# Extra TensorE passes in the drain of the edge loops, between output transposes, and between node-update batches

A Trainium2 kernel in raw Bass, reviewed for correctness before it was run.

## The reference

~~~python
import numpy as np
import jax
import jax.numpy as jnp
def _softmax(x, axis=-1):
    return jax.nn.softmax(x, axis=axis)
def _gelu(x):
    return jax.nn.gelu(x, approximate=True)
def _silu(x):
    return jax.nn.silu(x)
def _sigmoid(x):
    return jax.nn.sigmoid(x)
def _layernorm(x, axis=-1, eps=1e-05):
    m = jnp.mean(x, axis=axis, keepdims=True)
    v = jnp.var(x, axis=axis, keepdims=True)
    return (x - m) / jnp.sqrt(v + eps)
def _scatter_add(tgt, idx, src, axis=0):
    return tgt.at[idx].add(src)
def _segment_sum(src, seg, n):
    return jax.ops.segment_sum(src, seg, n)
kernel_name = 'mk_gnn_preln_d2_gnn_r8_92948c'
def setup_inputs(seed: int=0):
    np.random.seed(seed)
    _w = jnp.asarray
    def _rec_inputs():
        import jax
        import jax.numpy as jnp
        _gk = jax.random.key(seed)
        x = -0.0009044 + 1 * jax.random.normal(jax.random.fold_in(_gk, 1), (12500, 32), jnp.float32)
        src = jax.random.randint(jax.random.fold_in(_gk, 2), (400000,), 0, 12500, jnp.int32)
        dst = jnp.minimum((12500 * jax.random.uniform(jax.random.fold_in(_gk, 3), (400000,)) ** 2.0).astype(jnp.int32), 99999)
        _o = jnp.argsort(dst, stable=True)
        src = src[_o]
        dst = dst[_o]
        edge_attr_16 = 0.000196303 + 1.00016 * jax.random.normal(jax.random.fold_in(_gk, 12), (400000, 16), jnp.float32)
        edge_attr_32 = -9.77346e-05 + 0.999888 * jax.random.normal(jax.random.fold_in(_gk, 13), (400000, 32), jnp.float32)
        return (x, src, dst, edge_attr_16, edge_attr_32)
    x, src, dst, edge_attr_16, edge_attr_32 = _rec_inputs()
    def _L0_gnn_setup():
        import jax, jax.numpy as jnp
        import numpy as np
        N = 6250
        E = 200000
        DN = 32
        DE = 16
        DI = DN + DE
        DH = 2 * DI
        def _linear_params(key, fan_in, fan_out, dtype=jnp.float32):
            k1, k2 = jax.random.split(key)
            bound = 1.0 / np.sqrt(fan_in)
            w = jax.random.uniform(k1, (fan_in, fan_out), dtype, -bound, bound)
            b = jax.random.uniform(k2, (fan_out,), dtype, -bound, bound)
            return (w, b)
        key = jax.random.key(seed)
        ks = jax.random.split(key, 7)
        x = jax.random.normal(ks[0], (N, DN), dtype=jnp.float32)
        edge_index = jax.random.randint(ks[1], (2, E), 0, N, dtype=jnp.int64)
        edge_attr = jax.random.normal(ks[2], (E, DE), dtype=jnp.float32)
        w1a, b1a = _linear_params(ks[3], DI, DH)
        w1b, b1b = _linear_params(ks[4], DH, DH)
        w2a, b2a = _linear_params(ks[5], DN + DH, DI)
        w2b, b2b = _linear_params(ks[6], DI, DN)
        return {'x': x, 'edge_index': edge_index, 'edge_attr': edge_attr, 'w1a': w1a, 'b1a': b1a, 'w1b': w1b, 'b1b': b1b, 'w2a': w2a, 'b2a': b2a, 'w2b': w2b, 'b2b': b2b}
    _L0_gnn_all = _L0_gnn_setup()
    _L0_gnn_in = {k: v for k, v in _L0_gnn_all.items() if k in ('w1a', 'b1a', 'w1b', 'b1b', 'w2a', 'b2a', 'w2b', 'b2b')}
    del _L0_gnn_all
    def _L1_gnn_setup():
        import jax, jax.numpy as jnp
        import numpy as np
        N_NODES = 6250
        N_EDGES = 200000
        D_FEAT = 32
        key = jax.random.key(seed)
        k1, k2, k3, k4 = jax.random.split(key, 4)
        node_feat = jax.random.normal(k1, (N_NODES, D_FEAT), dtype=jnp.float32)
        edge_feat = jax.random.normal(k2, (N_EDGES, D_FEAT), dtype=jnp.float32)
        eps = jnp.zeros((1,), dtype=jnp.float32)
        src = jax.random.randint(k3, (N_EDGES,), 0, N_NODES, dtype=jnp.int64)
        dst = jax.random.randint(k4, (N_EDGES,), 0, N_NODES, dtype=jnp.int64)
        return {'node_feat': node_feat, 'edge_feat': edge_feat, 'eps': eps, 'src': src, 'dst': dst}
    _L1_gnn_all = _L1_gnn_setup()
    _L1_gnn_in = {k: v for k, v in _L1_gnn_all.items() if k in ('eps',)}
    del _L1_gnn_all
    return {'x': x, 'src': src, 'dst': dst, 'edge_attr_16': edge_attr_16, 'edge_attr_32': edge_attr_32, 'L0_gnn_w1a': _L0_gnn_in['w1a'], 'L0_gnn_b1a': _L0_gnn_in['b1a'], 'L0_gnn_w1b': _L0_gnn_in['w1b'], 'L0_gnn_b1b': _L0_gnn_in['b1b'], 'L0_gnn_w2a': _L0_gnn_in['w2a'], 'L0_gnn_b2a': _L0_gnn_in['b2a'], 'L0_gnn_w2b': _L0_gnn_in['w2b'], 'L0_gnn_b2b': _L0_gnn_in['b2b'], 'L1_gnn_eps': _L1_gnn_in['eps']}
def reference(x, src, dst, edge_attr_16, edge_attr_32, L0_gnn_w1a, L0_gnn_b1a, L0_gnn_w1b, L0_gnn_b1b, L0_gnn_w2a, L0_gnn_b2a, L0_gnn_w2b, L0_gnn_b2b, L1_gnn_eps):
    import jax
    import jax.numpy as jnp
    def _L0_gnn_ref(x, edge_index, edge_attr, w1a, b1a, w1b, b1b, w2a, b2a, w2b, b2b):
        import jax, jax.numpy as jnp
        import numpy as np
        N = 6250
        E = 200000
        DN = 32
        DE = 16
        DI = DN + DE
        DH = 2 * DI
        def _linear_params(key, fan_in, fan_out, dtype=jnp.float32):
            k1, k2 = jax.random.split(key)
            bound = 1.0 / np.sqrt(fan_in)
            w = jax.random.uniform(k1, (fan_in, fan_out), dtype, -bound, bound)
            b = jax.random.uniform(k2, (fan_out,), dtype, -bound, bound)
            return (w, b)
        row = edge_index[0]
        col = edge_index[1]
        h = jnp.concatenate([x[row], edge_attr], axis=1)
        h = jnp.maximum(h @ w1a + b1a, 0.0)
        h = h @ w1b + b1b
        s = jax.ops.segment_sum(h, col, num_segments=x.shape[0])
        cnt = jax.ops.segment_sum(jnp.ones((col.shape[0],), x.dtype), col, num_segments=x.shape[0])
        agg = s / jnp.maximum(cnt, 1.0)[:, None]
        h2 = jnp.concatenate([x, agg], axis=1)
        h2 = jnp.maximum(h2 @ w2a + b2a, 0.0)
        return h2 @ w2b + b2b
    def _L1_gnn_ref(node_feat, edge_feat, eps, src, dst):
        import jax, jax.numpy as jnp
        import numpy as np
        N_NODES = 6250
        N_EDGES = 200000
        D_FEAT = 32
        m = jax.nn.relu(node_feat[src] + edge_feat)
        neigh = jax.ops.segment_sum(m, dst, num_segments=node_feat.shape[0])
        return (1.0 + eps[0]) * node_feat + neigh
    edge_index = jnp.stack([src, dst])
    h = jnp.maximum(_layernorm(x, axis=-1), 0.0)
    x = x + _L0_gnn_ref(h, edge_index, edge_attr_16, L0_gnn_w1a, L0_gnn_b1a, L0_gnn_w1b, L0_gnn_b1b, L0_gnn_w2a, L0_gnn_b2a, L0_gnn_w2b, L0_gnn_b2b)
    h = jnp.maximum(_layernorm(x, axis=-1), 0.0)
    x = x + _L1_gnn_ref(h, edge_attr_32, L1_gnn_eps, src, dst)
    return x
_drawn_inputs = setup_inputs
def setup_inputs(seed=0):
    import zlib
    import numpy as np
    out = dict(_drawn_inputs(seed))
    spreads = {}
    factors = {'edge_attr_16': 8.0,
     'L0_gnn_w1a': 8.0,
     'L0_gnn_b1a': 33.149,
     'L0_gnn_w1b': 6.31,
     'L0_gnn_b1b': 51.679,
     'L0_gnn_b2a': 30.821,
     'L0_gnn_b2b': 7.765}
    for name, (base, spread) in spreads.items():
        noise = np.random.default_rng([zlib.crc32(name.encode()), seed]).standard_normal(out[name].shape)
        drawn = base * np.exp(spread * noise) if base else spread * noise
        out[name] = jnp.asarray(drawn.astype(out[name].dtype))
    for name, factor in factors.items():
        out[name] = (out[name] * factor).astype(out[name].dtype)
    return out
~~~

## The kernel before

This version passed the check below.

Parts that the change does not touch are left out, as marked.

~~~python
from collections import namedtuple
from contextlib import ExitStack
import concourse.bass as bass
from concourse import mybir
P = 128
WINDOW = 64
WINDOW_BITS = 6
TILES = 5
CHUNK = TILES * P
SLOTS = 5
ROW_PAD = 8
PIECE_BITS = 4
PICK_SLOTS = (0, 1, 2, 3, 4)
LN_EPS = 1e-5
F32 = mybir.dt.float32
F32R = mybir.dt.float32r
I32 = mybir.dt.int32
ALU = mybir.AluOpType
ACT = mybir.ActivationFunctionType
AX = mybir.AxisListType
Pick = namedtuple("Pick", "slot tile row place")
PICK_TABLE = (Pick(0, 4, 0, 0), Pick(1, 4, 1, 1), Pick(2, 4, 2, 2), Pick(3, 4, 3, 3), Pick(3, 3, 4, 5),
              Pick(4, 4, 5, 4))
PICK_ROWS = len(PICK_TABLE)
LAYER_PICKS = (tuple(pick for pick in PICK_TABLE if pick.tile == TILES - 1), PICK_TABLE)
BATCH_SLOTS = ((0, 1), (2, 3), (4,))
BATCH_OF_SLOT = (0, 0, 1, 1, 2)
# ... lines 28 to 31 left out
def since(homes, n):
    count = len(homes)
    for back in range(1, count + 1):
        if homes[(n - back) % count] == homes[n]:
            return back
def gnn_kernel(nc, x, src_cols, src_picks, dst_cols, dst_rows, edge16, edge32, w1a, b1a, w1b_t, b1b,
               w2a, b2a, w2b, b2b, eps, out):
    N, D = x.shape
    EDGE_ROWS = edge16.shape[1]
    D_EDGE = EDGE_ROWS // TILES
    PICK_ROW = P - D
    CHUNKS = edge16.shape[0]
    H1 = b1a.shape[0]
    H2 = b2a.shape[0]
    NP = 125
    BLOCKS = N // NP
    ITERS = CHUNKS // SLOTS
    SUMS = H1 + 1
    H2C = H2 + 1
    R_PAD = 64
    PSUM_COLS = 512
    LN_BLOCKS = 20
    LN_STEPS = BLOCKS // LN_BLOCKS
    GROUP = P // D
    GROUPS = BLOCKS // GROUP
    STEP_GROUPS = LN_BLOCKS // GROUP
    ROW_SLOTS = 4
    BATCH = 4
    BATCHES = BLOCKS // BATCH
    PAIRS = BATCH // 2
    AHEAD = 3
    PIECE = 1 << PIECE_BITS
    PIECES = -(-BLOCKS // PIECE)
    HIGH_BITS = 12
    OUT_BATCH = 10
    OUT_BATCHES = BLOCKS // OUT_BATCH
    OUT_BANKS = 7
    LATE_ENDS = (20, 40, 60, 80, 92, 100)
    PLACES = ITERS * PICK_ROWS
    SUM_COLS = N + 2 * WINDOW
    WIDES = 3
    SPLIT_ROWS = (slice(0, 112), slice(112, NP))
    assert ITERS == NP
    assert NP * BLOCKS == N and ITERS * SLOTS == CHUNKS and LN_BLOCKS * LN_STEPS == BLOCKS
    assert GROUP * GROUPS == BLOCKS and BATCH * BATCHES == BLOCKS and LN_BLOCKS % BATCH == 0
    assert 1 << WINDOW_BITS == WINDOW and ITERS < P and H2C <= R_PAD and BATCH * H2C <= PSUM_COLS
    assert PIECES >= 3 and STEP_GROUPS == SLOTS and LN_STEPS >= 3 and PIECE <= WINDOW
    assert PIECE * D <= PSUM_COLS and EDGE_ROWS < PICK_ROW
    assert all(end % BATCH == 0 for end in LATE_ENDS) and LATE_ENDS[-1] == BLOCKS and PAIRS * NP <= PSUM_COLS and OUT_BATCH * OUT_BATCHES == BLOCKS
    projected_rows = nc.dram_tensor("projected_rows", [N, H1], F32, kind="Internal").ap()
    hidden_rows = nc.dram_tensor("hidden_rows", [N, D], F32, kind="Internal").ap()
    base_rows = nc.dram_tensor("base_rows", [ITERS, ROW_PAD], I32, kind="Internal").ap()
    base_line = nc.dram_tensor("base_line", [ITERS, SLOTS], F32, kind="Internal").ap()
    owner_rows = nc.dram_tensor("owner_rows", [ITERS, PICK_ROWS, P], F32, kind="Internal").ap()
    far_rows = nc.dram_tensor("far_rows", [ITERS, ROW_PAD], I32, kind="Internal").ap()
    with ExitStack() as ctx:
        def sb(name, shape, dt=F32, scope=None):
            return (scope or ctx).enter_context(nc.sbuf_tensor(name, shape, dt))
        def sem(name):
            return ctx.enter_context(nc.semaphore(name))
        nodes = sb("nodes", [P, BLOCKS, D])
        hidden = sb("hidden", [P, BLOCKS, D])
        part_high = sb("part_high", [P, BLOCKS, D], F32R)
        part_low = sb("part_low", [P, BLOCKS, D], F32R)
        stats = sb("stats", [P, 4, BLOCKS])
        sums = sb("sums", [P, SUM_COLS])
        w_msg = sb("w_msg", [P, GROUP, H1])
        w_self = sb("w_self", [P, GROUP, H2])
        w_edge = sb("w_edge", [P, TILES, H1])
        w1b_ext_t = sb("w1b_ext_t", [P, SUMS])
# ... lines 102 to 134 left out
        owner_in = sb("owner_in", [P, PICK_ROWS, P])
        placed_rows = [sb(f"placed_rows{s}", [P, PIECE, D]) for s in range(2)]
        wide_rows = [sb(f"wide_rows{s}", [P, P]) for s in range(WIDES)]
        bank = [ctx.enter_context(nc.psum_tensor(f"bank{k}", [P, PSUM_COLS], F32)) for k in range(8)]
# ... lines 139 to 147 left out
        N_MEAN_WEIGHTS = 3
        N_LATE_WEIGHTS = 6
# ... lines 150 to 156 left out
        BATCHES_OF_PICKS = [[[n for n, pick in enumerate(picks) if pick.slot in slots] for slots in BATCH_SLOTS]
# ... lines 158 to 165 left out
        SCRATCH_EDGES = CHUNKS * TILES
        SCRATCH_ROWS = SCRATCH_EDGES + SLOTS * CHUNK
        SCRATCH = SCRATCH_ROWS + 5 * PLACES
# ... lines 169 to 177 left out
        FIRST_CODES = 4
# ... lines 179 to 181 left out
        ROWS_MOVED = 16 * len(SPLIT_ROWS)
# ... lines 183 to 242 left out
        def keep_high(act, masked, step, p):
            act.wait_ge(p["masked"], step + 1)
            nc.scalar.copy(part_high[0:NP, ln_blocks(step), :], masked[0:NP, :, :]).then_inc(p["high_copied"], 1)
        def gathered_rows(k, row):
            flat = gathered[k][:, :, :].rearrange("p t n -> p (t n)")[:, 0:TILES * row]
# ... lines 248 to 253 left out
        def prepare(scope):
# ... lines 255 to 285 left out
            N_DIAGONALS = 2 * GROUP
            N_EDGE_WEIGHTS = TILES + 2
            LEAD = 2
            CODE_STEP = LN_STEPS - 2
            TURN_CODES_AFTER = GROUPS - 3
# ... lines 291 to 296 left out
            def copy_projected(copy, on, g, done):
# ... lines 298 to 300 left out
                copy(projected[0:NP, g % ROW_SLOTS, :, :],
                     bank[2 + g % 2][0:NP, 0:GROUP * H1].rearrange("p (j n) -> p j n", n=H1)).then_inc(done, 1)
            with nc.Block() as block:
                @block.sync
# ... lines 305 to 416 left out
                def _(pe):
                    pe.wait_ge(ident_ready, 1)
                    def turn(g):
                        pe.wait_ge(normed, g * GROUP // LN_BLOCKS + 1)
                        if g >= 2:
                            pe.wait_ge(turned_copied, g - 1)
# ... lines 423 to 426 left out
                    for g in range(GROUPS):
# ... lines 428 to 435 left out
                        nc.tensor.matmul(bank[2 + g % 2][0:NP, 0:GROUP * H1], hidden_t[:, g % 2, 0:NP],
                                         w_msg[:, :, :].rearrange("p j n -> p (j n)"), start=True,
                                         stop=True).then_inc(products, 1)
                        if g >= 2:
                            pe.wait_ge(self_copied, g - 1)
                        nc.tensor.matmul(bank[4 + g % 2][0:NP, 0:GROUP * H2], hidden_t[:, g % 2, 0:NP],
                                         w_self[:, :, :].rearrange("p j n -> p (j n)"), start=True,
                                         stop=True).then_inc(self_products, 1)
                        if g == TURN_CODES_AFTER - 1:
                            pe.wait_ge(codes_ready, 1)
# ... lines 446 to 527 left out
        def sum_near_windows(layer, scope):
            width, row, table = (SUMS, H1, projected_rows) if layer == 0 else (D, D, hidden_rows)
            edge_in = [sem(f"edge_in{layer}_{k}") for k in range(SLOTS)]
            gather_in = gathers_in[layer]
            multiplied = sem("multiplied") if layer == 0 else None
            added = sem(f"added{layer}")
            rectified = sem(f"rectified{layer}")
# ... lines 535 to 538 left out
            NPICKS = len(picks)
            batches = BATCHES_OF_PICKS[layer]
            squares_up = sem(f"squares_up{layer}")
            owners_hot = [sem(f"owners_hot{layer}_{b}") for b in range(len(batches))]
            pieces_summed = sem(f"pieces_summed{layer}")
            pieces_placed = sem(f"pieces_placed{layer}")
            picked = sem(f"picked{layer}")
            picks_turned = sem("picks_turned") if layer == 0 else None
            picks_copied = sem("picks_copied") if layer == 0 else None
            offset_ready = sem("offset_ready") if layer == 0 else None
            farthest = sem("farthest") if layer == 0 else None
            cleared_low = sem("cleared_low") if layer == 0 else None
            if layer == 0:
                bound_steps = sem("bound_steps")
# ... lines 553 to 557 left out
            if layer:
                turned = sem("turned2")
                joined = sem("joined")
                stored = sem("stored")
            owner_hot = sb(f"owner_hot{layer}", [P, PIECES * NPICKS * P], F32R, scope=scope)
            places_flat = places[:, :, :].rearrange("p i r -> p (i r)")
            def batch_hot(b):
                first = PIECES * P * batches[b][0]
                return owner_hot[0:NP, first:first + PIECES * P * len(batches[b])]
            def batch_rows(b):
                return slice(picks[batches[b][0]].row, picks[batches[b][-1]].row + 1)
# ... lines 569 to 572 left out
            if layer == 0:
                LOOK, SELECT = 3, 3
                edge_home = [k % 3 for k in range(SLOTS)]
                pick_home = [5 + n % 2 for n in range(NPICKS)]
                wide_home = [n % WIDES for n in range(NPICKS)]
            else:
                LOOK, SELECT = 2, 1
                pick_home = [0, 1, 2, 5, 6, 7]
            window_home = [3 + k % 2 for k in range(SLOTS)]
            placed_home = [n % 2 for n in range(NPICKS)]
            ramp_home = [window_home[1], *window_home[1:]]
            ramp = {home: bank[home][:, PSUM_COLS - WINDOW:PSUM_COLS] for home in sorted(set(window_home))}
            GEN_STEP = (0, 2, 4) if layer == 0 else (1, 3, 4)
            piece_order = [0, PIECES - 1, *range(1, PIECES - 1)]
            products_of_a_pick = [(j, part) for j in piece_order for part in (part_high, part_low)]
            def picks_of(k):
                return [n for n, pick in enumerate(picks) if pick.slot == k]
            def tiles_in(k):
                return TILES - len(picks_of(k))
            def out_blocks(q):
                return slice(q * OUT_BATCH, (q + 1) * OUT_BATCH)
            picks_ahead = [sum(pick.slot < k - 1 for pick in picks) - (k == 0) if layer == 0
                           else sum(pick.slot < k for pick in picks) for k in range(SLOTS)]
            def at(i, k):
                return (i + k // SLOTS if k // SLOTS else i), k % SLOTS
            with nc.Block(no_gpsimd_drain=True) as block:
                @block.sync
                def _(sp):
                    def exchange_bounds():
                        sp.wait_ge(bounds_ready, 2)
                        sp.dma_start(base_line, low[0:ITERS, :]).then_inc(bounds_out, 16)
                        sp.dma_start(base_rows, low_i[0:ITERS, :]).then_inc(bounds_out, 16)
                        sp.dma_start(far_rows, far_n[0:ITERS, :]).then_inc(bounds_out, 16)
                        sp.wait_ge(bounds_out, 48)
                        sp.dma_start(base_all[:, :], base_line.rearrange("i s -> (i s)").partition_broadcast(P)
                                     ).then_inc(bounds_in, 16)
                        sp.dma_start(bases[:, :], base_rows.rearrange("i s -> (i s)").unsqueeze(0)
                                     ).then_inc(bounds_in, 16)
                        sp.dma_start(fars[:, :], far_rows.rearrange("i s -> (i s)").unsqueeze(0)
                                     ).then_inc(bounds_in, 16)
                    def load_edges(k, i):
                        if layer == 0:
                            sp.dma_start(edge_t[k][0:EDGE_ROWS, :],
                                         edge16[bass.ds(SLOTS * i + k, 1), :, :].rearrange("o d e -> (o d) e")
                                         ).then_inc(edge_in[k], 16)
                        else:
                            sp.dma_start(edge_r[k][:, :, :],
                                         edge32[bass.ds(SLOTS * i + k, 1), :, :, :].rearrange("o p t d -> (o p) t d")
                                         ).then_inc(edge_in[k], 16)
                    load_edges(0, 0)
                    if layer == 0:
                        sp.wait_ge(owners_out, ROWS_MOVED)
                        for b in range(len(batches)):
                            load_owners(layer, b, 0)
                    for k in range(1, SLOTS):
# ... lines 628 to 637 left out
                    with sp.Fori(0, ITERS - 1) as i:
                        for k in range(SLOTS):
                            if k < len(batches):
                                sp.wait_ge(owners_hot[k], i + 1)
                                load_owners(layer, k, i + 1)
# ... lines 643 to 651 left out
                    if layer:
                        for q in range(OUT_BATCHES):
                            sp.wait_ge(joined, q + 1)
                            move_rows(sp, lambda rows: out_view[rows, out_blocks(q), :],
                                      lambda rows: nodes[rows, out_blocks(q), :], stored)
                        sp.wait_ge(stored, ROWS_MOVED * OUT_BATCHES)
                @block.gpsimd
                def _(pool):
                    def gathers(k, i, first=False):
                        pool.wait_ge(index_in[layer][k], 16 * i + 16)
                        pool.wait_ge(rectified, SLOTS * i + (k + 1))
                        if not first:
                            pool.wait_ge(pieces_summed, NPICKS * i + (NPICKS + picks_ahead[k]))
                        pool.sem_inc(opened, 1)
                        for t in range(tiles_in(k)):
# ... lines 667 to 670 left out
                    for k in range(SLOTS):
                        gathers(k, 0, first=True)
                    with pool.Fori(1, ITERS) as i:
                        for k in range(SLOTS):
                            gathers(k, i)
                @block.tensor
                def _(pe):
                    def sum_pieces(n, i):
                        pe.wait_ge(owners_hot[BATCH_OF_SLOT[picks[n].slot]], i + 1)
                        pe.wait_ge(pieces_placed, NPICKS * i + (n + NPICKS + 1 - since(pick_home, n)))
                        for m, (j, part) in enumerate(products_of_a_pick):
                            b = slice(j * PIECE, min((j + 1) * PIECE, BLOCKS))
                            last = nc.tensor.matmul(
                                bank[pick_home[n]][:, 0:(b.stop - b.start) * D], pick_hot(n, j),
                                part[0:NP, b, :].rearrange("p b f -> p (b f)"),
                                start=(m == 0), stop=(m == len(products_of_a_pick) - 1))
                        last.then_inc(pieces_summed, 1)
                    def turn_pick(n, i):
                        pe.wait_ge(picked, NPICKS * i + (n + NPICKS + 1))
                        pe.wait_ge(picks_copied, NPICKS * i + (n + NPICKS))
                        nc.tensor.transpose(bank[7][:, 0:P], wide_rows[wide_home[n]][:, :], ident[:, :]
                                            ).then_inc(picks_turned, 1)
                    def edge_products(k, i):
                        pe.wait_ge(edge_in[k], 16 * i + 16)
                        rows = EDGE_ROWS + 1
                        if picks_of(k):
                            pe.wait_ge(picks_copied, NPICKS * i + (picks_of(k)[0] + NPICKS + 1))
                            rows = P
                        pe.wait_ge(rectified, SLOTS * i + (k + SLOTS + 1 - since(edge_home, k)))
                        nc.tensor.matmul(bank[edge_home[k]][:, 0:TILES * H1], edge_t[k][0:rows, :],
                                         w_edge[0:rows, :, :].rearrange("p t n -> p (t n)"),
                                         start=True, stop=True).then_inc(multiplied, 1)
                    def scatter(k, i):
                        pe.wait_ge(rectified, SLOTS * i + (k + SLOTS + 1))
                        pe.wait_ge(hot, SLOTS * i + (k + 1))
                        pe.wait_ge(summed, SLOTS * i + (k + SLOTS + 1 - since(window_home, k)))
                        for t in range(TILES):
                            last = nc.tensor.matmul(bank[window_home[k]][0:width, 0:WINDOW],
                                                    message[k][:, t, 0:width], onehot[k][:, t, :],
                                                    start=(t == 0), stop=(t == TILES - 1))
                        last.then_inc(windows, 1)
                    def chunks(i, first=False, last=False):
                        for k in range(SLOTS):
                            if not (last and k + LOOK >= SLOTS):
                                later, slot = at(i, k + LOOK)
                                for n in picks_of(slot):
                                    sum_pieces(n, later)
                            if layer == 0 and not (last and k + 1 >= SLOTS):
                                later, slot = at(i, k + 1)
                                edge_products(slot, later)
                            if layer == 0 and not (last and k + 2 >= SLOTS):
                                later, slot = at(i, k + 2)
                                for n in picks_of(slot):
                                    turn_pick(n, later)
                            if not (first and k == 0):
                                earlier, slot = at(i, k - 1)
                                scatter(slot, earlier)
                    pe.sem_inc(windows, SLOTS)
                    pe.wait_ge(ramps_ready, (layer + 1) * len(ramp))
                    pe.sem_inc(pieces_summed, NPICKS)
                    if layer == 0:
                        pe.sem_inc(multiplied, SLOTS)
                        pe.sem_inc(picks_turned, NPICKS)
                        pe.wait_ge(mean_weights_in, 16 * N_MEAN_WEIGHTS)
                        nc.tensor.matmul(bank[window_home[1]][0:SUMS, 0:H2], w1b_ext_t[0:H1, :], w2a_low[0:H1, :],
                                         start=True, stop=True).then_inc(w_mean_made, 1)
                    for k in range(LOOK):
                        for n in picks_of(k):
                            sum_pieces(n, 0)
                    if layer == 0:
                        for k in range(2):
                            for n in picks_of(k):
                                turn_pick(n, 0)
                        edge_products(0, 0)
                        pe.wait_ge(w_mean_copied, 1)
                    chunks(0, first=True)
                    with pe.Fori(1, ITERS - 1) as i:
                        chunks(i)
                    chunks(ITERS - 1, last=True)
                    scatter(SLOTS - 1, ITERS - 1)
                    if layer:
                        pe.wait_ge(summed, SLOTS * ITERS + SLOTS)
                        for q in range(OUT_BATCHES):
                            if q >= OUT_BANKS:
                                pe.wait_ge(joined, q - OUT_BANKS + 1)
                            for j in range(OUT_BATCH):
                                last = nc.tensor.transpose(bank[q % OUT_BANKS][0:NP, j * D:(j + 1) * D],
                                                           sums[0:D, q * OUT_BATCH + j:N:BLOCKS], ident[0:D, 0:D])
                            last.then_inc(turned, 1)
                @block.scalar
                def _(act):
                    def make_hots(b, i):
                        act.wait_ge(owners_in[layer][b], 16 * i + 16)
                        act.wait_ge(pieces_summed, NPICKS * i + (batches[b][-1] + 1))
                        hots = batch_hot(b).rearrange("p (j e) -> p j e", j=PIECES)
                        rows = owner_in[0:NP, batch_rows(b), :].rearrange("p r e -> p (r e)")
                        for j in range(PIECES):
                            last = nc.scalar.activation(hots[:, j, :], rows, ACT.Square,
                                                        bias=minus_piece[0:NP, j:j + 1], scale=1.0)
                        last.then_inc(squares_up, 1)
                        act.wait_ge(squares_up, len(batches) * i + (b + 1))
                        nc.scalar.activation(batch_hot(b), batch_hot(b).bitcast(F32), ACT.Relu, bias=1.0,
                                             scale=-1.0).then_inc(owners_hot[b], 1)
                    def copy_pick(n, i):
                        act.wait_ge(picks_turned, NPICKS * i + (n + NPICKS + 1))
                        slot = picks[n].slot
                        act.wait_ge(multiplied, SLOTS * i + (slot + 1))
                        nc.scalar.copy(edge_t[slot][PICK_ROW:P, :], bank[7][PICK_ROW:P, 0:P]).then_inc(picks_copied, 1)
                    def rectify(k, i):
                        act.wait_ge(windows, SLOTS * i + (k + 1))
                        act.wait_ge(added, SLOTS * i + (k + SLOTS + 1))
# ... lines 782 to 789 left out
                    def chunks(i, last=False):
                        for k in range(SLOTS):
# ... lines 792 to 796 left out
                            if not last:
                                for b in range(len(batches)):
                                    if GEN_STEP[b] == k:
                                        make_hots(b, i + 1)
                    act.sem_inc(rectified, SLOTS)
                    if layer == 0:
                        act.sem_inc(picks_copied, NPICKS)
                        make_hots(0, 0)
                        make_hots(1, 0)
# ... lines 806 to 809 left out
                        for k in range(2):
                            for n in picks_of(k):
                                copy_pick(n, 0)
                        if len(batches) > 2:
                            make_hots(2, 0)
                    else:
                        make_hots(0, 0)
                        make_hots(1, 0)
                        make_hots(2, 0)
                    with act.Fori(0, ITERS - 1) as i:
                        chunks(i)
                    chunks(ITERS - 1, last=True)
                @block.vector
                def _(dve):
# ... lines 824 to 854 left out
                    def select(n, i):
                        pick = picks[n]
                        placed = placed_rows[placed_home[n]]
                        dve.wait_ge(pieces_summed, NPICKS * i + (n + NPICKS + 1))
                        dve.wait_ge(picked, NPICKS * i + (n + NPICKS + 1 - since(placed_home, n)))
                        nc.vector.scalar_tensor_tensor(
                            out=placed[:, :, :], in0=spread(window_f[:, 0:PIECE], D, 2),
                            scalar=places_flat[:, bass.ds(PICK_ROWS * i + pick.place, 1)],
                            in1=bank[pick_home[n]][:, 0:PIECE * D].rearrange("p (b f) -> p b f", f=D),
                            op0=ALU.is_equal, op1=ALU.mult).then_inc(pieces_placed, 1)
                        dve.wait_ge(pieces_placed, NPICKS * i + (n + NPICKS + 1))
                        if layer == 0:
                            dve.wait_ge(picks_turned, NPICKS * i + (n + NPICKS + 1 - since(wide_home, n)))
                            rows = wide_rows[wide_home[n]][:, PICK_ROW:P]
                        else:
# ... lines 870 to 879 left out
                    def add_edges(k, i):
# ... lines 881 to 885 left out
                        else:
                            dve.wait_ge(edge_in[k], 16 * i + 16)
                            dve.wait_ge(picked, NPICKS * i + (picks_of(k)[-1] + NPICKS + 1))
                            tiles = TILES
                            other = edge_r[k][:, :, :]
# ... lines 891 to 911 left out
                    for home in ramp:
                        nc.vector.tensor_copy(ramp[home], window_f[:, :]).then_inc(ramps_ready, 1)
                    dve.sem_inc(added, SLOTS)
                    dve.sem_inc(summed, SLOTS)
# ... lines 916 to 950 left out
        def sum_far_windows(layer):
# ... lines 952 to 961 left out
            def chunk_messages(i, k):
                chunk = SLOTS * i + k
                with nc.Block() as block:
                    @block.sync
                    def _(sp):
                        sp.dma_start(index[0][:, :], src_cols[:, bass.ds(chunk, 1), :].rearrange("p o t -> p (o t)")
                                     ).then_inc(staged, 16)
                        if layer == 0:
                            sp.dma_start(edge_t[0][0:EDGE_ROWS, :], edge16[bass.ds(chunk, 1), :, :].rearrange(
                                "o d e -> (o d) e")).then_inc(edge_in, 16)
                        else:
                            sp.dma_start(edge_r[0][:, :, :], edge32[bass.ds(chunk, 1), :, :, :].rearrange(
                                "o p t d -> (o p) t d")).then_inc(edge_in, 16)
                    @block.gpsimd
                    def _(pool):
                        pool.wait_ge(staged, 16)
                        for t in range(TILES):
# ... lines 979 to 981 left out
                            ).then_inc(gather_in[k], 16)
                    @block.tensor
                    def _(pe):
                        if layer == 0:
                            pe.wait_ge(edge_in, 16)
                            nc.tensor.matmul(bank[0][:, 0:TILES * H1], edge_t[0][0:EDGE_ROWS + 1, :],
                                             w_edge[0:EDGE_ROWS + 1, :, :].rearrange("p t n -> p (t n)"),
                                             start=True, stop=True).then_inc(multiplied, 1)
                    @block.scalar
                    def _(act):
# ... lines 992 to 994 left out
                    def _(dve):
# ... lines 996 to 998 left out
                        if layer == 0:
                            dve.wait_ge(multiplied, 1)
                            other = bank[0][:, 0:TILES * H1].rearrange("p (t n) -> p t n", n=H1)
                        else:
                            dve.wait_ge(edge_in, 16)
                            other = edge_r[0][:, :, :]
# ... lines 1005 to 1007 left out
            def add_window(base, w):
                with nc.Block() as block:
                    @block.vector
                    def _(dve):
# ... lines 1012 to 1018 left out
                        nc.vector.tensor_tensor(sums[0:width, bass.ds(first, WINDOW)],
                                                sums[0:width, bass.ds(first, WINDOW)],
                                                bank[3][0:width, 0:WINDOW], ALU.add)
                    @block.tensor
                    def _(pe):
                        pe.wait_ge(hot, 1)
                        for t in range(TILES):
                            last = nc.tensor.matmul(bank[3][0:width, 0:WINDOW], message[0][:, t, 0:width],
                                                    onehot[0][:, t, :], start=(t == 0), stop=(t == TILES - 1))
                        last.then_inc(window, 1)
                clear(moved, hot, window)
            some = nc.values_load(far_flag[0:1, 0:1], min_val=0, max_val=N)
            with nc.If(some > 0):
                with nc.Fori(0, ITERS) as i:
                    for k in range(SLOTS):
                        chunk_messages(i, k)
                        base = nc.values_load(bases[0:1, bass.ds(ROW_PAD * i + k, 1)], min_val=0, max_val=N - 1)
                        last = nc.values_load(fars[0:1, bass.ds(ROW_PAD * i + k, 1)], min_val=0,
                                              max_val=(N - 1) // WINDOW)
                        with nc.Fori(1, last + 1) as w:
                            add_window(base, w)
                if layer:
                    with nc.Block() as block:
                        @block.sync
                        def _(sp):
                            sp.dma_start(index[0][:, :], src_cols[:, 0, :]).then_inc(staged, 16)
                            sp.wait_ge(staged, 16)
                    clear(staged)
        def update_nodes(scope):
            inverse = sb("inverse", [P, 2, BATCH], scope=scope)
            update = sb("update", [P, AHEAD, BATCH, R_PAD], scope=scope)
            update_t = sb("update_t", [P, 2, PAIRS, P], scope=scope)
            squares = sb("squares1", [P, LN_BLOCKS, D], scope=scope)
            norm = norm_semaphores(1)
            padded = sem("padded")
            normed = norm["normed"]
            means = sem("means")
            capped = sem("capped")
            inverted = sem("inverted_counts")
            scaled = sem("scaled")
            shifted = sem("shifted")
            updates = sem("updates")
            turned = sem("turned1")
            turned_copied = sem("turned_copied1")
            outputs = sem("outputs")
            advanced = sem("advanced")
            hidden_out = sem("hidden_out")
            LATE_STEPS = len(LATE_ENDS)
            last_batch = [end // BATCH - 1 for end in LATE_ENDS]
            parts = split_semaphores(1)
            masked = [sb(f"masked_late{s}", [P, LN_BLOCKS, D], scope=scope) for s in range(2)]
            SPLIT_AFTER = 4
# ... lines 1071 to 1074 left out
            def late_blocks(step):
                return slice(LATE_ENDS[step - 1] if step else 0, LATE_ENDS[step])
            TURN, OUTPUT = AHEAD, AHEAD + 2
            def blocks(q):
                return slice(q * BATCH, (q + 1) * BATCH)
            with nc.Block(no_gpsimd_drain=True) as block:
                @block.tensor
                def _(pe):
                    def mean(q):
                        if q >= AHEAD:
                            pe.wait_ge(scaled, q - AHEAD + 1)
                        for j in range(BATCH):
                            last = nc.tensor.matmul(bank[q % AHEAD][0:NP, j * H2C:(j + 1) * H2C],
                                                    sums[0:SUMS, q * BATCH + j:N:BLOCKS], w_mean[0:SUMS, :],
                                                    start=True, stop=True)
                        last.then_inc(means, 1)
                    def turn(q):
# ... lines 1092 to 1096 left out
                        for j in range(PAIRS):
                            last = nc.tensor.transpose(
                                bank[TURN + q % 2][:, j * NP:(j + 1) * NP],
                                update[0:NP, q % AHEAD, 2 * j:2 * j + 2, :].rearrange("p b f -> p (b f)"),
                                ident[0:NP, 0:NP])
                        last.then_inc(turned, 1)
                    for q in range(AHEAD):
                        mean(q)
                    turn(0)
                    for q in range(BATCHES):
                        if q + 1 < BATCHES:
                            turn(q + 1)
                        pe.wait_ge(turned_copied, q + 1)
                        if q >= 2:
                            pe.wait_ge(advanced, q - 1)
                        for j in range(PAIRS):
                            last = nc.tensor.matmul(bank[OUTPUT + q % 2][0:NP, j * 2 * D:(j + 1) * 2 * D],
                                                    update_t[:, q % 2, j, 0:NP],
                                                    w_out[:, :, :].rearrange("p j n -> p (j n)"),
                                                    start=True, stop=True)
                        last.then_inc(outputs, 1)
                        if q + AHEAD < BATCHES:
                            mean(q + AHEAD)
                @block.scalar
                def _(act):
                    def rectify(q):
                        act.wait_ge(shifted, q + 1)
                        nc.scalar.activation(update[0:NP, q % AHEAD, :, 0:H2], update[0:NP, q % AHEAD, :, 0:H2],
                                             ACT.Relu).then_inc(updates, 1)
                    def clear_sums(q):
                        act.wait_ge(means, q + 1)
                        nc.scalar.copy(sums[0:D, 0:N].rearrange("f (p b) -> f p b", b=BLOCKS)[:, :, blocks(q)],
                                       spread(zero_col[0:D, 0:1].broadcast_to([D, NP]), BATCH, 2))
                    def keep_late_high(step):
                        act.wait_ge(parts["masked"], step + 1)
                        nc.scalar.copy(part_high[0:NP, late_blocks(step), :], masked_late(step)
                                       ).then_inc(parts["high_copied"], 1)
                    nc.scalar.copy(sums[0:D, N:SUM_COLS], zero_col[0:D, 0:1].broadcast_to([D, SUM_COLS - N]))
                    rectify(0)
                    for q in range(BATCHES):
                        if q + 1 < BATCHES:
                            rectify(q + 1)
                        act.wait_ge(turned, q + 1)
                        if q >= 2:
                            act.wait_ge(outputs, q - 1)
# ... lines 1142 to 1240 left out
def kernel(**inputs):
# ... lines 1242 to 1261 left out
    args = [nc.dram_tensor(f"in_{k}", v.shape, _mybir.dt.from_np(v.dtype), kind="ExternalInput").ap()
            for k, v in arrays.items()]
    out = nc.dram_tensor("out_0", a["x"].shape, F32, kind="ExternalOutput").ap()
# ... lines 1265 to 1268 left out
~~~

## The change

The change keeps TensorE streaming where it would otherwise go idle, so that its clock does not fall back to half rate. A helper, `stream_passes`, issues matmuls over the already resident `part_high` into a PSUM bank whose contents nobody needs. The passes stand in for the piece sums that the last trip of each edge loop no longer issues. They also fill the wait before the last scatter, the gaps between output transposes, and the gaps between batches of the node update. Results are meant to stay untouched, because the passes write only spent or unused banks.

~~~diff
--- before.py
+++ after.py
@@ -65,8 +65,10 @@
     HIGH_BITS = 12
     OUT_BATCH = 10
     OUT_BATCHES = BLOCKS // OUT_BATCH
     OUT_BANKS = 7
+    FREE_BANK = 7
+    DRAIN_PASSES, BATCH_PASSES, OUT_PASSES = 10, 3, 2
     LATE_ENDS = (20, 40, 60, 80, 92, 100)
     PLACES = ITERS * PICK_ROWS
     SUM_COLS = N + 2 * WINDOW
     WIDES = 3
@@ -590,8 +592,9 @@
             def tiles_in(k):
                 return TILES - len(picks_of(k))
             def out_blocks(q):
                 return slice(q * OUT_BATCH, (q + 1) * OUT_BATCH)
+            idle_pick = NPICKS - 2 if layer == 0 else 0
             picks_ahead = [sum(pick.slot < k - 1 for pick in picks) - (k == 0) if layer == 0
                            else sum(pick.slot < k for pick in picks) for k in range(SLOTS)]
             def at(i, k):
                 return (i + k // SLOTS if k // SLOTS else i), k % SLOTS
@@ -714,8 +717,11 @@
                             if not (last and k + LOOK >= SLOTS):
                                 later, slot = at(i, k + LOOK)
                                 for n in picks_of(slot):
                                     sum_pieces(n, later)
+                            else:
+                                pe.wait_ge(pieces_placed, NPICKS * i + (NPICKS + idle_pick + 1))
+                                stream_passes(pick_home[idle_pick], len(products_of_a_pick))
                             if layer == 0 and not (last and k + 1 >= SLOTS):
                                 later, slot = at(i, k + 1)
                                 edge_products(slot, later)
                             if layer == 0 and not (last and k + 2 >= SLOTS):
@@ -746,8 +752,9 @@
                     chunks(0, first=True)
                     with pe.Fori(1, ITERS - 1) as i:
                         chunks(i)
                     chunks(ITERS - 1, last=True)
+                    stream_passes(pick_home[idle_pick], DRAIN_PASSES)
                     scatter(SLOTS - 1, ITERS - 1)
                     if layer:
                         pe.wait_ge(summed, SLOTS * ITERS + SLOTS)
                         for q in range(OUT_BATCHES):
@@ -756,8 +763,10 @@
                             for j in range(OUT_BATCH):
                                 last = nc.tensor.transpose(bank[q % OUT_BANKS][0:NP, j * D:(j + 1) * D],
                                                            sums[0:D, q * OUT_BATCH + j:N:BLOCKS], ident[0:D, 0:D])
                             last.then_inc(turned, 1)
+                            if q + 1 < OUT_BATCHES:
+                                stream_passes(FREE_BANK, OUT_PASSES)
                 @block.scalar
                 def _(act):
                     def make_hots(b, i):
                         act.wait_ge(owners_in[layer][b], 16 * i + 16)
@@ -1043,8 +1052,13 @@
                         def _(sp):
                             sp.dma_start(index[0][:, :], src_cols[:, 0, :]).then_inc(staged, 16)
                             sp.wait_ge(staged, 16)
                     clear(staged)
+        def stream_passes(home, passes):
+            for _ in range(passes):
+                nc.tensor.matmul(bank[home][:, 0:PIECE * D],
+                                 part_high[0:NP, 0:GROUP, :].rearrange("p b f -> p (b f)"),
+                                 part_high[0:NP, 0:PIECE, :].rearrange("p b f -> p (b f)"), start=True, stop=True)
         def update_nodes(scope):
             inverse = sb("inverse", [P, 2, BATCH], scope=scope)
             update = sb("update", [P, AHEAD, BATCH, R_PAD], scope=scope)
             update_t = sb("update_t", [P, 2, PAIRS, P], scope=scope)
@@ -1116,8 +1130,9 @@
                                                     start=True, stop=True)
                         last.then_inc(outputs, 1)
                         if q + AHEAD < BATCHES:
                             mean(q + AHEAD)
+                            stream_passes(FREE_BANK, BATCH_PASSES)
                 @block.scalar
                 def _(act):
                     def rectify(q):
                         act.wait_ge(shifted, q + 1)
~~~

## The check

The check is the build for the chip, then a run in the instruction-level simulator with its race detector on. The run must end, and the outputs must be finite and agree with the reference within bounds. The ways it can end:

A. it passes
B. a data race: two accesses to the same memory (SBUF, PSUM or DRAM) that nothing orders, a PSUM bank conflict among them
C. a semaphore race: a wait that different increments can meet, or an increment or clear that is not ordered with a wait and can change what the wait sees
D. deadlock or hang: instructions wait on each other for ever, whether the build finds the cycle, the simulator stops, or the run times out
E. NaN or inf turns up in an output or on the way
F. wrong values: finite, but they differ from the reference by more than the check allows
G. a read of memory that was never written or still holds another tile's data, or an access out of bounds
H. the build refuses the kernel: no space, an operand or instruction that the hardware rules do not allow, or a check of the builder such as low-precision accumulation
I. the chip stops the program with an error

## The review, before the run

**PSUM targets, edge loops.** Layer 0 has `NPICKS` = 5 and `idle_pick` = 3, so `pick_home[3]` is bank 6.
- Edge products hold banks 0–2, windows 3–4, pick 4 bank 5, and turns bank 7.
- The new wait is `pieces_placed >= 5*124 + 5 + 3 + 1 = 629` out of a final 630, so `select(3, 124)` has finished reading bank 6.
- The wait cannot hang. It first runs at k = 2, and at k = 1 `turn_pick(3, 124)` already waited for `picked` of that pick.

Layer 1 has `NPICKS` = 6 and `idle_pick` = 0, giving bank 0.
- The wait is 751 of a final 756.
- `sum_pieces(0, 124)` was issued at k = 3 of the trip before, so DVE can reach it.
- Bank 0 is written next by the q = 0 transposes, on the same engine, and matmuls complete in order.
- The `else` pairs with `if not (last ...)`, so it is built only for the peeled last trip.

**Bank 7 during output.** Transposes use `q % OUT_BANKS`, banks 0–6. Pick 5 of layer 1 lived in bank 7. Its read precedes the final `summed` count that PE waits for, and `select` waits on its own `pieces_placed`. Safe.

**Bank 7 in `update_nodes`.** Means use 0–2, turns 3–4, outputs 5–6. Bank 7 is free in the visible code.

**Operands.** The stationary operand is [125, 128], the moving operand [125, 512], both F32R, and the output is [128, 512] fp32, one bank. `sum_pieces` already uses this form. `part_high` is filled in `prepare`, so there is no uninitialised read. `start=True` on each pass discards old contents. The results are never read, so values cannot move.

**The SBUF source.** In the edge loops `part_high` is only read. In `update_nodes` it is being rebuilt for layer 1:

`nc.scalar.copy(part_high[0:NP, late_blocks(step), :], masked_late(step))`

`late_blocks(0)` is blocks 0:20. Each pass reads `part_high[0:NP, 0:GROUP, :]` and `part_high[0:NP, 0:PIECE, :]`, blocks 0:4 and 0:16. The bytes overlap entirely. Before the change, no PE instruction visible in this block read `part_high`.

The passes run after `mean(q + AHEAD)` for q = 0..21. Step 0 covers batches 0–4 (`last_batch[0]` = 4). With `SPLIT_AFTER = 4` its split probably falls near batch 8, well inside that range.

**What could order them.** `keep_late_high` waits only for `parts["masked"]` and increments `parts["high_copied"]`. No visible PE wait names either. The indirect paths:
- Suppose ACT does the copy in its trip s, after the turned copy. PE's pass in trip s needs `turned_copied >= s+1`, which ACT has already given, so PE may run beside the copy.
- The pass signals nothing. The next PE signals are `turn(s+2)` and the outputs of trip s+1. Both need later ACT work (`rectify(s+2)` or the next turned copy), so the copy cannot be waiting on them.
- If the copy came before the turned copy in trip s, pass s−1 would be exposed in the same way, because `turned >= s+1` comes from before that pass.
- `means` is incremented before the pass, so a wait on it does not cover the pass.
- Only an `advanced` increment that DVE gives after waiting on `high_copied`, lagging by just the right batches, could close it. That code is not shown, and such a stall would be odd in a pipelined loop.

Early passes are ordered before the copy through `outputs`, and late ones after it through ACT's later signals. At least one pass in the middle is ordered neither way. Wrong numbers cannot result, since the product is thrown away, but a race detector reports a read against an unordered write.

**Least trusted place:** `stream_passes(FREE_BANK, BATCH_PASSES)` in `update_nodes`, because of its source operand and not its bank.

A 13%, B 80%, C 1%, D 2%, E 0.5%, F 0.5%, G 1%, H 1.5%, I 0.5%

Forecast: B.

## The result

The version failed with a data race.

~~~text
RaceCondition: Single-core race (core 0)
WRITE(part_high) without proper synchronization with prior op READ(part_high) which is PE instruction #13372, but this WRITE is only synchronized with PE instructions through #13365.
Prior Instruction I-4018 :  PE Matmult out=[dt.float32@bank7_set:[[512, 128], [1, 512]]] in=[dt.float32r@part_high_set:[[3200, 125], [1, 512]], dt.float32r@part_high_set:[[3200, 125], [1, 128]]] start_tensor_calc=True stop_tensor_calc=True tile_size=(128, 128) tile_position=(0, 0) 
Current Instruction I-4318 : ACT TensorCopy wait:S[masked1]>=1 out=[dt.float32r@part_high_set:[[3200, 125], [1, 640]]] in=[dt.float32@masked_late0_set:[[640, 125], [1, 640]]]  update:S[high_copied1]++1
~~~

## The repair

A later version passed the same check. Against the failing version:

~~~diff
--- before.py
+++ after.py
@@ -61,19 +61,19 @@
     PAIRS = BATCH // 2
     AHEAD = 3
     PIECE = 1 << PIECE_BITS
     PIECES = -(-BLOCKS // PIECE)
     HIGH_BITS = 12
     OUT_BATCH = 10
     OUT_BATCHES = BLOCKS // OUT_BATCH
     OUT_BANKS = 7
     FREE_BANK = 7
-    DRAIN_PASSES, BATCH_PASSES, OUT_PASSES = 10, 3, 2
+    DRAIN_PASSES, WARM_BLOCKS, OUT_PASSES = 10, 8, 2
     LATE_ENDS = (20, 40, 60, 80, 92, 100)
     PLACES = ITERS * PICK_ROWS
     SUM_COLS = N + 2 * WINDOW
     WIDES = 3
     SPLIT_ROWS = (slice(0, 112), slice(112, NP))
     assert ITERS == NP
     assert NP * BLOCKS == N and ITERS * SLOTS == CHUNKS and LN_BLOCKS * LN_STEPS == BLOCKS
     assert GROUP * GROUPS == BLOCKS and BATCH * BATCHES == BLOCKS and LN_BLOCKS % BATCH == 0
     assert 1 << WINDOW_BITS == WINDOW and ITERS < P and H2C <= R_PAD and BATCH * H2C <= PSUM_COLS
@@ -1125,19 +1125,21 @@
                             pe.wait_ge(advanced, q - 1)
                         for j in range(PAIRS):
                             last = nc.tensor.matmul(bank[OUTPUT + q % 2][0:NP, j * 2 * D:(j + 1) * 2 * D],
                                                     update_t[:, q % 2, j, 0:NP],
                                                     w_out[:, :, :].rearrange("p j n -> p (j n)"),
                                                     start=True, stop=True)
                         last.then_inc(outputs, 1)
                         if q + AHEAD < BATCHES:
                             mean(q + AHEAD)
-                            stream_passes(FREE_BANK, BATCH_PASSES)
+                            nc.tensor.matmul(bank[FREE_BANK][0:NP, 0:WARM_BLOCKS * H2], ident[0:NP, 0:NP],
+                                             self_part[0:NP, 0:WARM_BLOCKS, :].rearrange("p b n -> p (b n)"),
+                                             start=True, stop=True)
                 @block.scalar
                 def _(act):
                     def rectify(q):
                         act.wait_ge(shifted, q + 1)
                         nc.scalar.activation(update[0:NP, q % AHEAD, :, 0:H2], update[0:NP, q % AHEAD, :, 0:H2],
                                              ACT.Relu).then_inc(updates, 1)
                     def clear_sums(q):
                         act.wait_ge(means, q + 1)
                         nc.scalar.copy(sums[0:D, 0:N].rearrange("f (p b) -> f p b", b=BLOCKS)[:, :, blocks(q)],
~~~

## Why

**The fault.** In `update_nodes` the change adds `stream_passes(FREE_BANK, BATCH_PASSES)` to the PE loop, after `mean(q + AHEAD)`. The helper takes both operands from `part_high`: `part_high[0:NP, 0:GROUP, :]` as stationary and `part_high[0:NP, 0:PIECE, :]` as moving operand. That is blocks 0:4 and 0:16.

In the same block ACT rewrites that tensor: `nc.scalar.copy(part_high[0:NP, late_blocks(step), :], masked_late(step))`. For step 0, `late_blocks` gives blocks 0:20. The read bytes lie wholly inside the written bytes.

**The message matches these two lines.**
- The prior op is a PE Matmult into `bank7` with a 512-column moving operand (`PIECE * D` = 16 × 32) and a 128-column stationary operand (`GROUP * D` = 4 × 32), both from `part_high`.
- The current op is the ACT copy of 640 columns, which is 20 blocks × 32. It waits on `S[masked1]>=1` and increments `high_copied1`. That is `keep_late_high(0)`.

**Why nothing orders them.** `keep_late_high` waits only for `parts["masked"]`, and the passes carry no `then_inc`. PE can announce that a pass has finished only through a later signal: `turned` of the next trip, then `outputs`, then `means`. The `means` increment of the pass's own trip sits before the pass.

Those later signals depend on ACT work that follows the copy. `outputs` of PE trip s+1 needs `turned_copied >= s+2`, which ACT gives, by the lines shown, in its own trip s+1. So if the copy falls in ACT trip s after that trip's turned copy, it cannot be waiting for the passes of PE trip s.

The simulator confirms such a gap: the write is synchronized with PE through #13365, and the read is #13372. If only matmuls and transposes are numbered, a distance of seven fits two readings:
- from the last output matmul, over four `mean` matmuls, to the third pass;
- from the last transpose of a `turn`, over two output and four `mean` matmuls, to the first pass.

The evidence does not choose between them.

**The repair.** The line that removes the fault is the replacement of that call by one matmul on `ident[0:NP, 0:NP]` and `self_part[0:NP, 0:WARM_BLOCKS, :]`. After it, this PE loop's added work no longer reads `part_high`, so the copy has no read by that added work to wait for. This is a cure and not a silencing: the conflicting access is gone and no check was relaxed.

The output still goes to `FREE_BANK`, so the bank was not at fault. Its width, `WARM_BLOCKS * H2` = 8 × 48 = 384 columns, still fits one bank. Replacing `BATCH_PASSES` by `WARM_BLOCKS` is only the constant that goes with this.

`DRAIN_PASSES`, `OUT_PASSES` and the other `stream_passes` calls are unchanged in the version that passed. So the passes in the edge loops and between output transposes, with their banks and the new `pieces_placed` wait, were not faulty under this check.

**Not settled.** The trip in which the copy is issued lies in lines left out, as do the DVE waits before `masked1` and whatever writes `self_part`. That `self_part` and `ident` are safe to read there rests on the later version passing. A counter on the passes that ACT waits for before the copy would order only the passes it counts; the later passes need one of ACT's later signals, such as the next turned copy, or a wait for `high_copied`. Such waits can stall their engines, and none was run.

## On a chip

No harm to the result is to be expected. The product lands in bank 7, which nothing shown in `update_nodes` reads, and later piece sums overwrite it with `start=(m == 0)`; the Trainium skill's SBUF page gives PE no SBUF write port, so the read cannot damage the copy. This rests on the code shown and that page, with no chip run.

## The review in hindsight

The review chose B and named the pair in the message: the bank 7 passes of `update_nodes` reading `part_high` against the step 0 copy in `keep_late_high`.

The deciding step was to go past the bank. After finding bank 7 free, it asked who writes the source operand in that block, compared blocks 0:16 with blocks 0:20, and saw the overlap. It then followed PE's signals after a pass ("The pass signals nothing") and showed that the next ones need later ACT work, so the copy could not already be waiting on them. Given a trip inside the range of the passes, which the review took as probable, that made the argument independent of the hidden lines that place the copy, except for a DVE wait on `high_copied`, which the review named and judged unlikely.

It also noted that `means` is incremented before the pass and that the discarded product rules out wrong values, which separated B from F. Its clearance of the edge-loop and output passes held: the repair left them as they were and passed. No real flaw shows.

## What to carry to other kernels

When filler work is added to keep an engine busy, check its sources as well as its destination. A tensor that is constant in one block may be rebuilt by another engine in the next, so list its writers afresh for each place the helper is called. A read whose result is thrown away is still an access that the race detector counts. Another engine can learn that an instruction without an increment has finished only through a later signal or barrier of its engine. So check that the writer waits for such a signal and that reads issued after it wait for the write, or feed the filler operands that nothing rewrites in that block.
